# Extra identity matmuls on TensorE through the routing and weight-preparation prologue, to keep the array active

A Trainium2 kernel in raw Bass, reviewed for correctness before it was run.

## The reference

~~~python
import numpy as np
import jax
import jax.numpy as jnp
def _softmax(x, axis=-1):
    return jax.nn.softmax(x, axis=axis)
def _gelu(x):
    return jax.nn.gelu(x, approximate=True)
def _silu(x):
    return jax.nn.silu(x)
def _sigmoid(x):
    return jax.nn.sigmoid(x)
def _layernorm(x, axis=-1, eps=1e-05):
    m = jnp.mean(x, axis=axis, keepdims=True)
    v = jnp.var(x, axis=axis, keepdims=True)
    return (x - m) / jnp.sqrt(v + eps)
def _scatter_add(tgt, idx, src, axis=0):
    return tgt.at[idx].add(src)
def _segment_sum(src, seg, n):
    return jax.ops.segment_sum(src, seg, n)
kernel_name = 'mk_macaron_d1_jaxref_r8_0da64a'
def setup_inputs(seed: int=0):
    np.random.seed(seed)
    _w = jnp.asarray
    def _L0_attn_setup():
        import jax, jax.numpy as jnp
        import numpy as np
        BATCH, SEQ, D_EMBED, N_HEADS, D_HEAD = (1, 256, 128, 16, 64)
        MASK_VAL = 10000000000.0
        key = jax.random.key(seed)
        ks = jax.random.split(key, 5)
        s = 1.0 / np.sqrt(D_EMBED).astype(np.float32)
        return {'x': jax.random.normal(ks[0], (BATCH, SEQ, D_EMBED), jnp.float32), 'W_Q': jax.random.normal(ks[1], (N_HEADS, D_HEAD, D_EMBED), jnp.float32) * s, 'W_K': jax.random.normal(ks[2], (N_HEADS, D_HEAD, D_EMBED), jnp.float32) * s, 'W_V': jax.random.normal(ks[3], (N_HEADS, D_HEAD, D_EMBED), jnp.float32) * s, 'W_O': jax.random.normal(ks[4], (N_HEADS, D_EMBED, D_HEAD), jnp.float32) * s}
    _L0_attn_in = _L0_attn_setup()
    def _L0_ffn_setup():
        import jax, jax.numpy as jnp
        import numpy as np
        NEG_INF = jnp.float32(-1000000000.0)
        def _router(x, Wr, br, top_k=2):
            logits = jnp.einsum('bsd,de->bse', x, Wr) + br
            _, top_idx = jax.lax.top_k(logits, top_k)
            num_experts = logits.shape[-1]
            mask = jnp.any(top_idx[..., None] == jnp.arange(num_experts), axis=-2)
            sparse_logits = jnp.where(mask, logits, NEG_INF)
            weights = jax.nn.softmax(sparse_logits, axis=-1)
            return (weights, top_idx, mask)
        key = jax.random.key(seed)
        ks = jax.random.split(key, 8)
        B, S, D, E, H = (4, 256, 128, 8, 512)
        sd = 1.0 / np.sqrt(D)
        sh = 1.0 / np.sqrt(H)
        x = jax.random.normal(ks[0], (B, S, D), dtype=jnp.float32)
        Wr = jax.random.normal(ks[1], (D, E), dtype=jnp.float32) * sd
        br = jnp.zeros((E,), dtype=jnp.float32)
        W1 = jax.random.normal(ks[2], (E, D, H), dtype=jnp.float32) * sd
        b1 = jnp.zeros((E, H), dtype=jnp.float32)
        W2 = jax.random.normal(ks[3], (E, H, D), dtype=jnp.float32) * sh
        b2 = jnp.zeros((E, D), dtype=jnp.float32)
        return {'x': x, 'Wr': Wr, 'br': br, 'W1': W1, 'b1': b1, 'W2': W2, 'b2': b2}
    _L0_ffn_in = _L0_ffn_setup()
    _d = {'L0_attn_x': _L0_attn_in['x'], 'L0_attn_W_Q': _L0_attn_in['W_Q'], 'L0_attn_W_K': _L0_attn_in['W_K'], 'L0_attn_W_V': _L0_attn_in['W_V'], 'L0_attn_W_O': _L0_attn_in['W_O'], 'L0_ffn_Wr': _L0_ffn_in['Wr'], 'L0_ffn_br': _L0_ffn_in['br'], 'L0_ffn_W1': _L0_ffn_in['W1'], 'L0_ffn_b1': _L0_ffn_in['b1'], 'L0_ffn_W2': _L0_ffn_in['W2'], 'L0_ffn_b2': _L0_ffn_in['b2']}
    _x0 = _d['L0_attn_x']
    _d['L0_attn_x'] = jax.random.normal(jax.random.fold_in(jax.random.key(seed), 1), (8, 512, 128), dtype=_x0.dtype)
    del _x0
    return _d
def reference(L0_attn_x, L0_attn_W_Q, L0_attn_W_K, L0_attn_W_V, L0_attn_W_O, L0_ffn_Wr, L0_ffn_br, L0_ffn_W1, L0_ffn_b1, L0_ffn_W2, L0_ffn_b2):
    def _L0_attn_ref(x, W_Q, W_K, W_V, W_O):
        import jax, jax.numpy as jnp
        import numpy as np
        BATCH, SEQ, D_EMBED, N_HEADS, D_HEAD = (1, 256, 128, 16, 64)
        MASK_VAL = 10000000000.0
        q = jnp.einsum('ahe,bce->bach', W_Q, x)
        k = jnp.einsum('ahe,bce->bach', W_K, x)
        v = jnp.einsum('ahe,bce->bach', W_V, x)
        n = x.shape[1]
        scores = jnp.einsum('bach,baCh->bacC', k, q)
        causal = jnp.tril(jnp.ones((n, n), dtype=bool))
        masked = jnp.where(causal, scores, jnp.float32(-MASK_VAL))
        attn = jax.nn.softmax(masked / np.float32(np.sqrt(D_HEAD)), axis=-1)
        z = jnp.einsum('bacC,baCh->bach', attn, v)
        out = jnp.einsum('aeh,bach->bce', W_O, z)
        return out
    def _L0_ffn_ref(x, Wr, br, W1, b1, W2, b2):
        import jax, jax.numpy as jnp
        import numpy as np
        NEG_INF = jnp.float32(-1000000000.0)
        def _router(x, Wr, br, top_k=2):
            logits = jnp.einsum('bsd,de->bse', x, Wr) + br
            _, top_idx = jax.lax.top_k(logits, top_k)
            num_experts = logits.shape[-1]
            mask = jnp.any(top_idx[..., None] == jnp.arange(num_experts), axis=-2)
            sparse_logits = jnp.where(mask, logits, NEG_INF)
            weights = jax.nn.softmax(sparse_logits, axis=-1)
            return (weights, top_idx, mask)
        weights, top_idx, mask = _router(x, Wr, br, top_k=2)
        num_experts = W1.shape[0]
        out = jnp.zeros_like(x)
        for e in range(num_experts):
            h = jax.nn.relu(jnp.einsum('bsd,dh->bsh', x, W1[e]) + b1[e])
            y = jnp.einsum('bsh,hd->bsd', h, W2[e]) + b2[e]
            w = weights[:, :, e] * mask[:, :, e].astype(x.dtype)
            out = out + y * w[:, :, None]
        return out
    x = L0_attn_x
    x = x + 0.5 * _L0_ffn_ref(_layernorm(x, axis=-1), L0_ffn_Wr, L0_ffn_br, L0_ffn_W1, L0_ffn_b1, L0_ffn_W2, L0_ffn_b2)
    x = x + _L0_attn_ref(_layernorm(x, axis=-1), L0_attn_W_Q, L0_attn_W_K, L0_attn_W_V, L0_attn_W_O)
    x = x + 0.5 * _L0_ffn_ref(_layernorm(x, axis=-1), L0_ffn_Wr, L0_ffn_br, L0_ffn_W1, L0_ffn_b1, L0_ffn_W2, L0_ffn_b2)
    return x
_drawn_inputs = setup_inputs
def setup_inputs(seed=0):
    import zlib
    import numpy as np
    out = dict(_drawn_inputs(seed))
    spreads = {'L0_ffn_br': (0.0, 0.1), 'L0_ffn_b1': (0.0, 0.1), 'L0_ffn_b2': (0.0, 0.1)}
    factors = {}
    for name, (base, spread) in spreads.items():
        noise = np.random.default_rng([zlib.crc32(name.encode()), seed]).standard_normal(out[name].shape)
        drawn = base * np.exp(spread * noise) if base else spread * noise
        out[name] = jnp.asarray(drawn.astype(out[name].dtype))
    for name, factor in factors.items():
        out[name] = (out[name] * factor).astype(out[name].dtype)
    return out
~~~

## The kernel before

This version passed the check below.

Parts that the change does not touch are left out, as marked.

~~~python
import concourse.bass as bass
from concourse import mybir
from contextlib import ExitStack
def macaron_block_kernel(
    nc: bass.Bass,
    x: bass.AP,
    w_q: bass.AP,
    w_k: bass.AP,
    w_v: bass.AP,
    w_o: bass.AP,
    w_r: bass.AP,
    b_r: bass.AP,
    w_1: bass.AP,
    b_1: bass.AP,
    w_2: bass.AP,
    b_2: bass.AP,
    out: bass.AP,
):
    fp32 = mybir.dt.float32
    fp32r = mybir.dt.float32r
    bf16 = mybir.dt.bfloat16
    i32 = mybir.dt.int32
    ALU = mybir.AluOpType
    ACT = mybir.ActivationFunctionType
    AX = mybir.AxisListType
    P = 128
    BATCH, SEQ, D = x.shape
    HEADS, DH, _ = w_q.shape
    TOKENS = BATCH * SEQ
    TILES = TOKENS // P
    QT = SEQ // P
    PAIRS = HEADS // 2
    STEPS = BATCH * PAIRS
    EXPERTS, _, HIDDEN = w_1.shape
    CHUNKS = HIDDEN // P
    TOP = 2
    SCALE = float(DH) ** -0.5
    EPS = 1e-5
    MASKED = -1e10
    R = 2
    TS = R * P
    ROW = D + 16
    TOK, BEST, GATE1, STEP = range(D, D + 4)
    EARLY = 8
    NTS = [0, (TOP * TOKENS + EXPERTS * (TS - 1)) // TS]
# ... lines 46 to 49 left out
    SEEN = range(3, 7)
    ORDERED = whole_by(SEEN[-1])
    UNITS_LEFT = (TOP * TOKENS - EARLY * P + EXPERTS * (P - 1)) // P
    LATE_HALVES = EXPERTS + 1 if (UNITS_LEFT - EXPERTS) % 2 else EXPERTS
    LAST_FULL = (UNITS_LEFT - LATE_HALVES) // 2 - ORDERED
    FIRST_NEEDED = EXPERTS - 1
    LAST_KINDS = [0] * FIRST_NEEDED + [1] * FIRST_NEEDED + [1] * (LATE_HALVES - FIRST_NEEDED) + [0] * (LAST_FULL - FIRST_NEEDED)
    HALVES = [1] * EARLY + [0] * ORDERED + LAST_KINDS
    NTS[0] = len(HALVES)
    FIRST = [0, NTS[0]]
    RESULTS = [sum(P if h else TS for h in HALVES[:n]) for n in range(NTS[0] + 1)]
    assert TOP * 2 * SEQ - EXPERTS * (P - 1) > (EARLY - 1) * P and whole_by(SEEN[0]) > 0
    LANDED = {0: 2, EARLY: SEEN[0], **{EARLY + whole_by(b - 1): b for b in SEEN[1:]}, EARLY + ORDERED: BATCH}
# ... lines 63 to 76 left out
    UNITS = [(0, range(0, 2)), (0, range(2, 5)), (0, range(5, BATCH)), *((1, range(b, b + 1)) for b in range(BATCH))]
    U1 = 3
    TABLES = [[(0, EARLY, range(0, 2)), (EARLY, EARLY + ORDERED, range(2, SEEN[-1])), (EARLY + ORDERED, NTS[0], range(SEEN[-1], BATCH))],
              [(0, full_tiles(6), range(0, 6)), (full_tiles(6), full_tiles(7), range(6, 7)), (full_tiles(7), NTS[1], range(7, BATCH))]]
    TURNS = [(EARLY + 1, TABLES[0][2][0]), ()]
    FIRST_DONE = TABLES[0][2][0] + 2 * FIRST_NEEDED
# ... lines 83 to 85 left out
    RING, YRING = [5, 3], 16
    BEHIND = 5
    UNDERWAY = 8
    BLANK_AT = EARLY + 4
    WHOLE_AT, LAST_AT, NORM_AT = 1, 9, NTS[0] - 5
    FETCH_AT, COMBINE_AT = 34, 35
    LAST_PUT_AT = 9
    ctx = ExitStack()
    with ctx:
        def sb(name, shape, dt=fp32):
            return ctx.enter_context(nc.sbuf_tensor(name, shape, dt))
        def sem(name):
            return ctx.enter_context(nc.semaphore(name))
        ident = sb("ident", [P, P])
        causal = sb("causal", [P, SEQ])
        before_bf = sb("before_bf", [P, P], bf16)
# ... lines 102 to 131 left out
        P_COL = [0, P, 3 * P, 6 * P]
        PT_COL = [0, 4 * P, 7 * P, 9 * P]
# ... lines 134 to 160 left out
        inv_dram = nc.dram_tensor("inv_dram", [2, 2, P, QT], fp32).ap()
# ... lines 162 to 169 left out
        WIDE = max(len(batches) for _, batches in UNITS) * QT
# ... lines 171 to 180 left out
        REGION = TOKENS + TS
        SPARE = EXPERTS * REGION
# ... lines 183 to 217 left out
        LAST = NTS[0] - EARLY - ORDERED
# ... lines 219 to 255 left out
        x_slots = [nc.dram_tensor(f"x_slots{f}", [SPARE + TS, ROW], fp32).ap() for f in range(2)]
        y_tiles = nc.dram_tensor("y_tiles", [RESULTS[-1], D], fp32).ap()
        y_rows = nc.dram_tensor("y_rows", [TOP * TOKENS + NTS[1] * TS, D], fp32).ap()
        out_rows = out.rearrange("b s d -> (b s) d")
        x_rows = x.rearrange("b s d -> (b s) d")
        psum = ctx.enter_context(nc.psum_tensor("psum", [P, 8, 512], fp32))
        bank = [psum[:, i, :] for i in range(8)]
        x_loaded = [sem(f"x_loaded{u}") for u in range(U1)]
        wr_loaded = sem("wr_loaded")
# ... lines 265 to 292 left out
        EARLY_THERE, EARLY_CHOSEN, GROUPS, KINDS = range(1, 5)
# ... lines 294 to 347 left out
        S_USES, PT_USES, PT_ACT, PT_DVE, V_PAIRS = 3, 5, 3, 2, 4
# ... lines 349 to 357 left out
        def table_of(f, n):
            return [n0 <= n < n1 for n0, n1, _ in TABLES[f]].index(True)
        def tables(f, t):
            return f * len(TABLES[0]) + t + 1
# ... lines 362 to 370 left out
        def first_unit(g):
            return [g in batches for _, batches in UNITS[:U1]].index(True)
        def rows_of(u):
            f, batches = UNITS[u]
            return xr1[batches[0] % 2] if f else xr0[:, unit_tiles(u), :]
        SCATTERED = 16 * TOP * QT
        def pair_cols(i):
            return slice(i % PAIRS * P, (i % PAIRS + 1) * P)
        LONG, SHORT, SIDES = bank[0:2], bank[2:4], bank[4:6]
        RING_A, RING_B, RING_C, O_BANK = bank[4:8]
        Q_BANK, K_BANK = bank[2:4]
        XT_BANK, AUX = bank[2], bank[3]
        WT_BANKS = [bank[0], bank[1], bank[2]]
        LOGIT_BANKS = [bank[5], bank[2], bank[5]]
        H_BANKS = [(bank[0], bank[1]), (bank[4], bank[5])]
        Y_BANKS = [bank[6], bank[7]]
        RANKS0, FACTS0 = AUX[:, 0:64], AUX[:, 64:64 + 2 * LAST]
        TAKEN = bank[4][:, 256:256 + EXPERTS]
# ... lines 389 to 405 left out
        TURN_STEP, PUT_STEP, JOIN_STEP = 4, 4, 5
        KEY_STEP, ORDER_STEP, LIST_STEP = 2, 3, 5
# ... lines 408 to 513 left out
        def _(pool):
            pool.memset(ident[:, :], 0.0).then_inc(ident_zero, 1)
            pool.memset(ones[:, :], 1.0)
            pool.wait_ge(ident_zero, 1)
            pool.affine_select(out=ident[:, :], in_=ident[:, :], compare_op=ALU.not_equal, fill=1.0, base=0,
                               pattern=[[-1, P]], channel_multiplier=1).then_inc(ident_ready, 1)
            pool.iota(number[:, :], pattern=[[0, 1]], base=0, channel_multiplier=1)
            pool.iota(own_row[:, :], pattern=[[1, EXPERTS]], base=0, channel_multiplier=0,
                      allow_small_or_imprecise_dtypes=True).then_inc(numbered, 1)
            pool.memset(blank[:, :], 0.0)
            pool.memset(causal[:, :], 0.0)
# ... lines 525 to 530 left out
            for n0 in range(NTS[0]):
                if n0 == 0 or HALVES[n0] != HALVES[n0 - 1]:
                    n1 = next((n for n in range(n0, NTS[0]) if HALVES[n] != HALVES[n0]), NTS[0])
                    pool.memset(size[:, n0:n1], float(P if HALVES[n0] else TS))
                    pool.iota(result_at[:, n0:n1], pattern=[[P if HALVES[n0] else TS, n1 - n0]], base=RESULTS[n0], channel_multiplier=0,
                              allow_small_or_imprecise_dtypes=True)
            pool.memset(batches_ahead[:, :], 0.0)
            for rows in (xr0, *xr1):
# ... lines 539 to 543 left out
            pool.iota(expert_no[:, :], pattern=[[1, EXPERTS]], base=0, channel_multiplier=0,
                      allow_small_or_imprecise_dtypes=True)
            pool.affine_select(out=before_bf[:, :], in_=before_bf[:, :], compare_op=ALU.is_gt, fill=0.0, base=0,
                               pattern=[[1, P]], channel_multiplier=-1)
            for row in (next_row[:, :], reached[:, 0, :]):
                pool.iota(row, pattern=[[REGION, EXPERTS]], base=0, channel_multiplier=0,
                          allow_small_or_imprecise_dtypes=True)
            pool.iota(slot_no[:, :], pattern=[[1, R]], base=0, channel_multiplier=R,
                      allow_small_or_imprecise_dtypes=True)
            pool.iota(tile_no[:, :], pattern=[[1, max(NTS)]], base=0, channel_multiplier=0,
                      allow_small_or_imprecise_dtypes=True)
            for kind, row in enumerate((full_no, half_no)):
                for n0 in range(LAST):
                    if LAST_KINDS[n0] == kind and (n0 == 0 or LAST_KINDS[n0 - 1] != kind):
                        n1 = next((n for n in range(n0, LAST) if LAST_KINDS[n] != kind), LAST)
                        pool.iota(row[:, n0:n1], pattern=[[1, n1 - n0]], base=LAST_KINDS[:n0].count(kind), channel_multiplier=0,
                                  allow_small_or_imprecise_dtypes=True)
            pool.iota(behind[:, :, :], pattern=[[TS, NTS[1]], [1, R]], base=TOKENS, channel_multiplier=R,
                      allow_small_or_imprecise_dtypes=True).then_inc(const_ready, 1)
            pool.wait_ge(const_ready, 2)
            pool.tensor_scalar(behind[:, :, :], behind[:, :, :], 1.0 / TOKENS, None, ALU.mult)
# ... lines 565 to 644 left out
        def _(act):
# ... lines 646 to 665 left out
            def prepare_bias():
                act.wait_ge(bias_ps, 1)
                act.activation(b1_t[:, :], bank[5][:, 0:EXPERTS * CHUNKS], ACT.Copy).then_inc(bias_ready, 1)
            def take_for_attention(b, source):
                act.wait_ge(xat_ps, b + 1)
# ... lines 671 to 777 left out
            def turned_rows(g):
                take_rows(g, bank[6 + g % 2])
            turned_rows(0)
            turned_rows(1)
# ... lines 782 to 803 left out
        def _(dve):
# ... lines 805 to 977 left out
            def seek_tiles(t):
# ... lines 979 to 991 left out
                after(step)
                dve.tensor_scalar(key_diag[:, :], ident[:, :], key[:, 0:1], None, ALU.mult).then_inc(key_ready, 1)
                yield
                step = mark(dve.scalar_tensor_tensor(out=there[:, :], in0=facts[:, 2:3], scalar=1.0 if last else float(TS), in1=todo[:, :],
# ... lines 996 to 1569 left out
            def place_unit(u):
                yield from choose(u)
                yield from weigh(u)
                yield from place_rows(u, bank[4])
            def split_all():
                for n in range(6):
# ... lines 1576 to 1593 left out
            finish(choose(2))
            side_by_side(chain_of(weigh(2), place_rows(2, bank[4])), split_all())
            dve.wait_ge(const_ready, 3)
            dve.wait_ge(w2_loaded, 32)
# ... lines 1598 to 1603 left out
        def _(pe):
            def transpose_rows(g, rows, dst):
                if g >= BATCH:
                    pe.wait_ge(xr_ready, g + 1)
                for t in range(QT):
                    ins = pe.transpose(dst[:, t * P:(t + 1) * P], rows[:, t, 0:D], ident[:, :])
                ins.then_inc(xrt_ps, 1)
            def logits(g, dst, col, weights=wr_sb):
                pe.wait_ge(xt_taken, g + 1)
                for t in range(QT):
                    to = col + t * EXPERTS
                    ins = pe.matmul(dst[:, to:to + EXPERTS], xt[g % 2][:, t * P:(t + 1) * P], weights[:, :], start=True, stop=True)
                ins.then_inc(logits_ps, 1)
            def turn_tokens(g):
                pe.wait_ge(x_loaded[first_unit(g)], 16)
                wait(pe, xt_taken, g - 1)
                transpose_rows(g, xs[:, g * QT:(g + 1) * QT, :], bank[6 + g % 2])
            def first_logits(g):
                logits(g, LOGIT_BANKS[first_unit(g)], g * QT * EXPERTS, wr_centred)
            def count(u, dst):
                pe.wait_ge(counts_ready, u + 1)
                w = unit_tiles(u).stop - unit_tiles(u).start
                wide = w * EXPERTS
                pe.matmul(dst[:, 0:wide], before_bf[:, :], count_bf[:, 0:wide], start=True, stop=False)
                for t in range(1, w):
                    pe.matmul(dst[:, t * EXPERTS:wide], ones_bf[:, :], count_bf[:, 0:wide - t * EXPERTS],
# ... lines 1630 to 1635 left out
            def spread_keys(t, dst):
                pe.wait_ge(key_ready, t + 1)
                pe.matmul(dst[:, 0:P], ones[:, :], key_diag[:, :], start=True, stop=True).then_inc(keys_ps, 1)
            def order_tiles(t, dst):
                pe.wait_ge(there_ready, t + 1)
                pe.matmul(dst[:, 0:1], later_bf[:, :], ones_bf[:, 0:1], start=True, stop=True).then_inc(order_ps, 1)
            def list_tiles(t, dst):
                pe.wait_ge(hits_ready, t + 1)
                pe.matmul(dst[:, 8:8 + 3 * NTS[1]], ones[:, :], hits[:, :, :].rearrange("p i n -> p (i n)"), start=True, stop=True).then_inc(facts_ps, 1)
            def order_early():
                pe.wait_ge(ranked_ready, EARLY_THERE)
                pe.matmul(RANKS0[:, 0:1], before_bf[:, :], there_bf[:, :], start=True, stop=True).then_inc(ranked_ps, 1)
            def count_early():
                pe.wait_ge(ranked_ready, EARLY_CHOSEN)
                pe.matmul(TAKEN, ones_bf[:, :], taken_bf[:, :], start=True, stop=True).then_inc(ranked_ps, 1)
            def order_whole():
                pe.wait_ge(ranked_ready, GROUPS)
                g = len(SEEN)
                pe.matmul(RANKS0[:, 16:16 + g], before_bf[:, :], group_bf[:, :], start=True, stop=True)
                pe.matmul(RANKS0[:, 16 + g:16 + 2 * g], ones_bf[:, :], group_bf[:, :], start=True, stop=True).then_inc(ranked_ps, 1)
            def order_last():
                pe.wait_ge(ranked_ready, KINDS)
                pe.matmul(RANKS0[:, 32:36], before_bf[:, :], kinds_bf[:, :], start=True, stop=True)
                pe.matmul(RANKS0[:, 36:40], ones_bf[:, :], kinds_bf[:, :], start=True, stop=True).then_inc(ranked_ps, 1)
            def list_first(t):
                n0, n1, _ = TABLES[0][t]
# ... lines 1662 to 1668 left out
            def prepare_bias():
                rows = EXPERTS * CHUNKS
                pe.transpose(bank[5][:, 0:rows], b1_nat, ident[0:rows, 0:rows]).then_inc(bias_ps, 1)
            def prepare_weights(n):
                pe.wait_ge(w_loaded, 64)
                wait(pe, wt_hi_ready, n - 2)
                wait(pe, wt_lo_ready, min(n - 2, 6))
                for a in range(4):
                    j = 4 * (n % 2) + a
                    rows = (wq_nat, wk_nat, wv_nat)[n // 2][:, j, :] if n < 6 else wo_nat[:, 2 * j:2 * j + 2, :].rearrange("e a h -> e (a h)")
                    ins = pe.transpose(WT_BANKS[n % 3][:, a * P:(a + 1) * P], rows, ident[:, :])
                ins.then_inc(wt_ps, 1)
            def split_matmul(dst, hi, lo, moving_hi, moving_lo):
                pe.matmul(dst, lo, moving_hi, start=True, stop=False)
                pe.matmul(dst, hi, moving_lo, start=False, stop=False)
                return pe.matmul(dst, hi, moving_hi, start=False, stop=True)
            def transpose_x(f, n):
                c = FIRST[f] + n
# ... lines 1687 to 1691 left out
                for r in range(1 if half(f, n) else R):
                    ins = pe.transpose(XT_BANK[:, r * P:(r + 1) * P], xg[ring_slot(c)][:, r * ROW:r * ROW + D], ident[:, :])
                ins.then_inc(xgt_ps, 1)
            def up_half(f, n):
# ... lines 1696 to 1699 left out
                for k in range(CHUNKS):
                    ins = pe.matmul(H_BANKS[side(f, n)][k // 2][:, k % 2 * P:(k % 2 + 1) * P], w1_raw[ring_slot(c)][:, k * P:(k + 1) * P], xh[side(f, n)][:, :],
                                    start=True, stop=True)
                    if k % 2 == 1:
                        ins.then_inc(up_ps, 1)
# ... lines 1705 to 1730 left out
            def know(f, n):
                if starts_table(f, n):
                    pe.wait_ge(tabled, tables(f, table_of(f, n)))
                known[f, n] = expert(mybir.EngineType.PE, f, n)
            def turn_for_attention(b):
                pe.wait_ge(xa_ready, b + 1)
                for t in range(QT):
                    ins = pe.transpose(RING_A[:, t * P:(t + 1) * P], xa[b % 2][:, t, :], ident[:, :])
                ins.then_inc(xat_ps, 1)
            def experts(f):
                if f == 0:
                    transpose_x(f, 0)
                    know(f, 0)
                for n in range(f, NTS[f]):
                    turning = n + 1 in TURNS[f]
                    if not turning and n + 1 < NTS[f]:
                        transpose_x(f, n + 1)
                    up(f, n)
                    if f == 1 and n == 1:
                        project_out(STEPS - 1)
                    if f == 1 and n == 2:
                        pe.wait_ge(o_added, BATCH)
                    if n >= 1:
                        down(f, n - 1)
                    if turning:
                        transpose_x(f, n + 1)
                    if f == 0 and n == WHOLE_AT:
                        order_whole()
                    if f == 0 and n == WHOLE_AT + 2:
                        list_first(1)
                    if f == 0 and n == LAST_AT:
                        order_last()
                    if f == 0 and n == LAST_AT + 3:
                        list_first(2)
                    if n + 1 < NTS[f]:
                        know(f, n + 1)
                    if f == 1 and n == 1:
                        order_tiles(1, AUX[:, P:])
                    if f == 1 and n == 2:
                        list_tiles(1, AUX[:, 2 * P:])
                    if f == 1 and n == 4:
                        pe.wait_ge(tabled, tables(1, 1))
                        transpose_rows(15, rows_of(U1 + 7), AUX)
                    if f == 1 and n == 5:
                        logits(15, AUX, 0)
                    if f == 1 and n == 8:
                        pe.wait_ge(logits_taken, U1 + 8)
                        count(U1 + 7, AUX)
                    if f == 1 and n == 11:
                        spread_keys(2, AUX)
                    if f == 1 and n == 12:
                        order_tiles(2, AUX[:, P:])
                    if f == 1 and n == 13:
                        list_tiles(2, AUX[:, 2 * P:])
                if f == 0:
                    turn_for_attention(0)
                down(f, NTS[f] - 1)
            def project_k(i):
                b = i // PAIRS
                if i % PAIRS == 0:
                    pe.wait_ge(xn_lo_ready, b + 1)
                split_matmul(K_BANK, wk_hi[:, pair_cols(i)], wk_lo[:, pair_cols(i)], xn_hi[b % 2][:, :], xn_lo[b % 2][:, :]).then_inc(qk_ps, 1)
            def project_q(i):
                b = i // PAIRS
                split_matmul(Q_BANK, wq_hi[:, pair_cols(i)], wq_lo[:, pair_cols(i)], xn_hi[b % 2][:, :], xn_lo[b % 2][:, :]).then_inc(qk_ps, 1)
            def project_v(c, ring):
                first = c // V_PAIRS * V_PAIRS
                b = first // PAIRS
                if c % PAIRS == 0:
                    pe.wait_ge(xn_lo_ready, b + 1)
                rows = slice(c % QT * P, (c % QT + 1) * P)
                cols = slice(pair_cols(first).start, pair_cols(first).start + V_PAIRS * P)
                split_matmul(ring, xn_hi[b % 2][:, rows], xn_lo[b % 2][:, rows], wv_hi[:, cols], wv_lo[:, cols]).then_inc(v_ps, 1)
            def scores(i, t):
                tile = slice(t * P, (t + 1) * P)
                for n, (k, q) in enumerate(((k_lo, q_hi), (k_hi, q_lo), (k_hi, q_hi))):
                    k, q = k[i % 2], q[i % 2]
                    for h in range(2):
                        m = slice(h * DH, (h + 1) * DH)
                        ins = pe.matmul(score_tile(t, h), k[m, tile], q[m, 0:(t + 1) * P], start=(n == 0), stop=(n == 2))
                return ins
            def ring_a_taken(i):
                b, s = divmod(i, PAIRS)
                if s == TURN_STEP and b + 1 < BATCH:
                    pe.wait_ge(xn_lo_ready, b + 2)
                if b > 0 and s == route_step(b):
                    pe.wait_ge(xt_taken, BATCH + b)
                if b > 0 and s == route_step(b) + 1:
                    pe.wait_ge(logits_taken, U1 + b)
                if counted(i) is not None:
                    pe.wait_ge(places_taken, U1 + counted(i) + 1)
                if b == BATCH - 1 and s == KEY_STEP:
                    pe.wait_ge(there_ready, 1)
                if b == BATCH - 1 and s == ORDER_STEP:
                    pe.wait_ge(hits_ready, 1)
                if b == BATCH - 1 and s == LIST_STEP:
                    pe.wait_ge(tabled, tables(1, 0))
            def transposes(i):
                squares = [(h, k, t) for h in range(2) for k in range(QT) for t in range(k, QT)]
                for g in range(5):
                    if i < STEPS - 1:
                        if g == 1:
                            pe.wait_ge(max_ready, S_USES * (i + 1) + 1)
                        if g == 3:
                            pe.wait_ge(max_ready, S_USES * (i + 1) + 2)
                        if g == 4:
                            pe.wait_ge(pt_act, PT_ACT * i + 1)
                    else:
                        if g == 1:
                            ring_a_taken(i)
                        if g == 2:
                            pe.wait_ge(z_ready, i)
                        if g == 3:
                            pe.wait_ge(pt_act, PT_ACT * i + 1)
                        if g == 4:
                            pe.wait_ge(pt_dve, PT_DVE * i + 1)
                    for n, (h, k, t) in enumerate(squares[4 * g:4 * g + 4]):
                        col = P_COL[t] + k * P
                        ins = pe.transpose(turned_bank(i, g)[:, n * P:(n + 1) * P], probs[i % 2][h][:, col:col + P], ident[:, :])
                    ins.then_inc(pt_ps, 1)
            def attend(i):
                pe.wait_ge(v_ready, QT * (i // V_PAIRS + 1))
                pe.wait_ge(pt_act, PT_ACT * (i + 1))
                pe.wait_ge(pt_dve, PT_DVE * (i + 1))
                for k in range(QT):
                    for h in range(2):
                        m = slice(h * DH, (h + 1) * DH)
                        col = i % V_PAIRS * P + h * DH
                        ins = pe.matmul(RING_C[m, k * P:SEQ], v_sb[i // V_PAIRS % 2][:, k, col:col + DH],
                                        probs_t[:, h * 10 * P + PT_COL[k]:h * 10 * P + PT_COL[k] + SEQ - k * P], start=(k == 0), stop=(k == QT - 1))
                ins.then_inc(z_ps, 1)
            def project_out(i):
                pe.wait_ge(z_ready, i + 1)
                wait(pe, o_added, i // PAIRS)
                for t in range(QT):
                    ins = pe.matmul(O_BANK[:, t * D:(t + 1) * D], z_sb[:, t * P:(t + 1) * P], wo_t[:, pair_cols(i)],
                                    start=(i % PAIRS == 0 and t == 0), stop=(i % PAIRS == PAIRS - 1), skip_group_check=True)
                ins.then_inc(o_ps, 1)
            def attention():
                project_k(0)
                project_q(0)
                for c in range(QT - 1):
                    if c > 1:
                        pe.wait_ge(v_ready, c - 1)
                    project_v(c, (RING_A, RING_B)[c % 2])
                for i in range(STEPS):
                    b, s = divmod(i, PAIRS)
                    pe.wait_ge(qk_lo_ready, 2 * (i + 1))
                    scores(i, 3).then_inc(s_ps, 1)
                    scores(i, 2).then_inc(s_ps, 1)
                    pe.wait_ge(v_ready, min(i + QT - 1, STEPS))
                    if i > 0:
                        ring_a_taken(i - 1)
                    scores(i, 1)
                    scores(i, 0).then_inc(s_ps, 1)
                    if i > 1:
                        project_out(i - 2)
                    if i > 0:
                        pe.wait_ge(exp_done, S_USES * i)
                        transposes(i - 1)
                    pe.wait_ge(max_ready, S_USES * i + 2)
                    if i + 1 < STEPS:
                        project_k(i + 1)
                    pe.wait_ge(max_ready, S_USES * (i + 1))
                    if i + QT - 1 < STEPS:
                        project_v(i + QT - 1, RING_B)
                    if i + 1 < STEPS:
                        wait(pe, pt_act, PT_ACT * i)
                        project_q(i + 1)
                    else:
                        transpose_x(1, 0)
                    if s == TURN_STEP and b + 1 < BATCH:
                        turn_for_attention(b + 1)
                    if b > 0 and s == route_step(b):
                        transpose_rows(BATCH + b - 1, rows_of(U1 + b - 1), RING_A)
                    if b == BATCH - 1 and s == LIST_STEP:
                        list_tiles(0, RING_A[:, P:])
                    if b > 0 and s == route_step(b) + 1:
                        logits(BATCH + b - 1, RING_A, 0)
                    if counted(i) is not None:
                        count(U1 + counted(i), RING_A)
                    if b == BATCH - 1 and s == KEY_STEP:
                        spread_keys(0, RING_A)
                    if b == BATCH - 1 and s == ORDER_STEP:
                        order_tiles(0, RING_A)
                    if i > 0:
                        attend(i - 1)
                pe.wait_ge(max_ready, S_USES * STEPS)
                up(1, 0)
                know(1, 0)
                pe.wait_ge(exp_done, S_USES * STEPS)
                transposes(STEPS - 1)
                project_out(STEPS - 2)
                spread_keys(1, AUX)
                know(1, 1)
                transpose_x(1, 1)
                attend(STEPS - 1)
            def place_unit(u):
                wait(pe, places_taken, u)
                count(u, bank[4])
            pe.wait_ge(ident_ready, 1)
            pe.wait_ge(wr_loaded, 16)
            pe.matmul(AUX[:, 3 * P:3 * P + EXPERTS], ones[:, :], wr_sb[:, :], start=True, stop=True).then_inc(centre_ps, 1)
            turn_tokens(0)
            turn_tokens(1)
            pe.wait_ge(centred, 1)
            first_logits(0)
            first_logits(1)
            turn_tokens(2)
            turn_tokens(3)
            pe.wait_ge(const_ready, 2)
            place_unit(0)
            first_logits(2)
            turn_tokens(4)
            order_early()
            first_logits(3)
            turn_tokens(5)
            list_first(0)
            count_early()
            first_logits(4)
            first_logits(5)
            turn_tokens(6)
            first_logits(6)
            turn_tokens(7)
            first_logits(7)
            place_unit(1)
            for n in range(3):
                prepare_weights(n)
            place_unit(2)
            for n in range(3, 8):
                prepare_weights(n)
            pe.wait_ge(logits_taken, U1)
            pe.wait_ge(router_w_loaded, 32)
            prepare_bias()
            pe.wait_ge(places_taken, U1)
            pe.wait_ge(wt_hi_ready, 8)
            pe.wait_ge(wt_lo_ready, 6)
            pe.wait_ge(bias_ready, 1)
            pe.wait_ge(w2_loaded, 32)
            experts(0)
            attention()
            experts(1)
_INS = ["L0_attn_x", "L0_attn_W_Q", "L0_attn_W_K", "L0_attn_W_V", "L0_attn_W_O", "L0_ffn_Wr", "L0_ffn_br",
        "L0_ffn_W1", "L0_ffn_b1", "L0_ffn_W2", "L0_ffn_b2"]
_OUTS = [((8, 512, 128), "float32")]
def kernel(**inputs):
    import numpy as _np
    import concourse.bacc as _bacc
    from concourse import mybir as _mybir
    from concourse.bass_utils import run_bass_kernel_spmd as _run
    nc = _bacc.Bacc("TRN2", target_bir_lowering=False, num_devices=1)
    arrays, args = {}, []
    for name in _INS:
        a = _np.ascontiguousarray(inputs[name])
        arrays[f"in_{name}_dram"] = a
        args.append(nc.dram_tensor(f"in_{name}_dram", a.shape, _mybir.dt.from_np(a.dtype), kind="ExternalInput").ap())
    for i, (shape, dtype) in enumerate(_OUTS):
        dt = _mybir.dt.from_np(_np.dtype(dtype))
        args.append(nc.dram_tensor(f"out_{i}_dram", shape, dt, kind="ExternalOutput").ap())
    macaron_block_kernel(nc, *args)
    r = _run(nc, [arrays], core_ids=[0])
    return r.results[0]["out_0_dram"]
~~~

## The change

The prologue before `experts(0)` leaves TensorE idle in stretches while it waits for loads, routing decisions and weight splits, so the array's clock gate can fall back to half rate. The change adds `keep_running(times)`, which issues identity-by-identity matmuls into the first 128 columns of PSUM bank 0, and places bursts of 2 to 16 of them at the expected gaps. Their results are discarded. The first expert tiles should then start with the array already at full clock.

~~~diff
--- before.py
+++ after.py
@@ -1927,22 +1927,30 @@
                 attend(STEPS - 1)
             def place_unit(u):
                 wait(pe, places_taken, u)
                 count(u, bank[4])
+            def keep_running(times):
+                for _ in range(times):
+                    pe.matmul(bank[0][:, 0:P], ident[:, :], ident[:, :], start=True, stop=True)
             pe.wait_ge(ident_ready, 1)
+            keep_running(4)
             pe.wait_ge(wr_loaded, 16)
             pe.matmul(AUX[:, 3 * P:3 * P + EXPERTS], ones[:, :], wr_sb[:, :], start=True, stop=True).then_inc(centre_ps, 1)
+            keep_running(2)
             turn_tokens(0)
             turn_tokens(1)
             pe.wait_ge(centred, 1)
             first_logits(0)
             first_logits(1)
+            keep_running(4)
             turn_tokens(2)
             turn_tokens(3)
+            keep_running(4)
             pe.wait_ge(const_ready, 2)
             place_unit(0)
             first_logits(2)
             turn_tokens(4)
+            keep_running(3)
             order_early()
             first_logits(3)
             turn_tokens(5)
             list_first(0)
@@ -1952,11 +1960,13 @@
             turn_tokens(6)
             first_logits(6)
             turn_tokens(7)
             first_logits(7)
+            keep_running(8)
             place_unit(1)
             for n in range(3):
                 prepare_weights(n)
+            keep_running(12)
             place_unit(2)
             for n in range(3, 8):
                 prepare_weights(n)
             pe.wait_ge(logits_taken, U1)
@@ -1966,8 +1976,9 @@
             pe.wait_ge(wt_hi_ready, 8)
             pe.wait_ge(wt_lo_ready, 6)
             pe.wait_ge(bias_ready, 1)
             pe.wait_ge(w2_loaded, 32)
+            keep_running(16)
             experts(0)
             attention()
             experts(1)
 _INS = ["L0_attn_x", "L0_attn_W_Q", "L0_attn_W_K", "L0_attn_W_V", "L0_attn_W_O", "L0_ffn_Wr", "L0_ffn_br",
~~~

## The check

The check is the build for the chip, then a run in the instruction-level simulator with its race detector on. The run must end, and the outputs must be finite and agree with the reference within bounds. The ways it can end:

A. it passes
B. a data race: two accesses to the same memory (SBUF, PSUM or DRAM) that nothing orders, a PSUM bank conflict among them
C. a semaphore race: a wait that different increments can meet, or an increment or clear that is not ordered with a wait and can change what the wait sees
D. deadlock or hang: instructions wait on each other for ever, whether the build finds the cycle, the simulator stops, or the run times out
E. NaN or inf turns up in an output or on the way
F. wrong values: finite, but they differ from the reference by more than the check allows
G. a read of memory that was never written or still holds another tile's data, or an access out of bounds
H. the build refuses the kernel: no space, an operand or instruction that the hardware rules do not allow, or a check of the builder such as low-precision accumulation
I. the chip stops the program with an error

## The review, before the run

The Trainium skill's TensorE page says the PE clock starts throttled and falls back after an idle window of about 3.4 µs. The motive is therefore sound. What must hold is that every write to `bank[0][:, 0:P]` comes when no other engine still needs those bytes.

**Operands.** `keep_running` reads only `ident`. The first burst follows `pe.wait_ge(ident_ready, 1)`, and the Pool code shown finishes `ident` with the `affine_select` that raises that semaphore. Both operands are fp32 [128, 128], and the output is 128 fp32 columns in one bank. Shape, dtype and initialisation are safe.

**Semaphores.** The added matmuls carry no `then_inc` and add no wait. All increment counts and thresholds are unchanged, so no new deadlock or semaphore race can arise. Matmuls complete in program order, so increments on later instructions still mean what they meant.

**Who else uses bank 0.** `WT_BANKS = [bank[0], bank[1], bank[2]]` uses it in the prologue, `H_BANKS` uses it in `experts`, and `LONG = bank[0:2]` includes it for `attention`. `LOGIT_BANKS` are banks 5, 2 and 5. Token turns use banks 6 and 7, `AUX` is bank 3, and counts and `TAKEN` are in bank 4.

**Bursts before `place_unit(1)`** (4, 2, 4, 4, 3, 8). No `prepare_weights` has run yet, and no bank 0 user is visible in this stretch. These look safe.

**Burst of 16 before `experts(0)`.** Bank 0 last held units n = 0, 3 and 6. PE has passed `pe.wait_ge(wt_hi_ready, 8)` and `pe.wait_ge(wt_lo_ready, 6)`, so all eight first-part reads and six remainder reads are done. The following `up(0, 1)` write is on the same engine and in order. Safe.

**Burst of 12 after `for n in range(3): prepare_weights(n)`.** This is the place that deserves the least trust.
- `prepare_weights(0)` transposes four blocks of W_Q into `WT_BANKS[0]`, which is `bank[0][:, 0:512]`, and raises `wt_ps` to 1. Units 1 and 2 go to banks 1 and 2.
- The consumers must then read bank 0 for the high and low parts, announced by `wt_hi_ready` and `wt_lo_ready`.
- PE learns that bank 0 is free only through `wait(pe, wt_hi_ready, n - 2)` and `wait(pe, wt_lo_ready, min(n - 2, 6))`. For n = 0, 1, 2 the thresholds are -2, -1 and 0, so nothing is waited for. The first real threshold, 1, belongs to n = 3, which comes after the burst and after `place_unit(2)`.
- Between the unit 0 transposes and the burst, the only other wait is `pe.wait_ge(w_loaded, 64)`, which concerns input DMAs.

The burst therefore overwrites `bank[0][:, 0:128]`, W_Q block j = 0, with nothing ordering it after the consumers' reads.

The timing also points to a real overlap. PE reaches the burst straight after eight more transposes, while the readers have just been released by `wt_ps`. On DVE, `split_all()` is run beside `chain_of(weigh(2), place_rows(2, bank[4]))`. The `place_rows(2, ...)` part needs the count that PE issues after the burst. At least some low-part work can fall after the overwrite.

Even a reader of columns 128:512 would share a bank and quadrants with a concurrent PE write. The skill's PSUM page lists that as a collision the hardware does not arbitrate.

**If no detector stopped it**, a reader would take identity instead of W_Q block 0. The first pair of heads would get finite but wrong queries. That is a later symptom of the same missing order.

**Accumulation flags.** Each dummy uses `start=True, stop=True`. No accumulation group is open in bank 0 at any of the insertion points, so no cleared bit matters. No NaN source appears.

The repair is to wait for `wt_hi_ready` and `wt_lo_ready` to reach 1 before that burst, or to aim it at a bank with no pending reader.

Chances: A 4%, B 86%, C 1%, D 1%, E 1%, F 5%, G 1%, H 1%, I 0%.

Forecast: B

## The result

The version failed with a data race.

~~~text
PsumBankConflict: PSUM bank conflict (core 0): Activation READ(psum) and the earlier PE WRITE(psum) both use PSUM bank 0, partitions 0-31, and nothing orders them: the earlier instruction is PE instruction #167 and engine Activation is only synchronized with PE instructions through #153. Two engines may not access one 2048-byte PSUM bank within the same 32-partition quadrant at the same time, reads included and whether or not their bytes overlap (here partitions 0-127 on PE and 0-127 on Activation): the bank is one single-ported RAM per partition and the hardware does not arbitrate. On trn2 the NEFF runs to completion and NRT reports TRAINIUM_NC_ERROR_TYPE_PSUM_COLLISION (NRT_EXEC_COMPLETED_WITH_ERR, code 1004), a colliding read can return corrupted data and a colliding Activation or DVE write is mostly dropped; measured for every pairing of a PE write, an Activation read or write and a DVE read or write in one block, clean across quadrants and across banks. Order the two with a semaphore wait, or put them on different banks. (neuron-cc's scheduler fences such pairs, in a pass concourse does not run; Tile serializes the accesses to each PSUM bank.)
Prior Instruction I-14525 :  PE Matmult out=[dt.float32@psum_set:[[4096, 128], [1, 128]]] in=[dt.float32@ident_set:[[128, 128], [1, 128]], dt.float32@ident_set:[[128, 128], [1, 128]]] start_tensor_calc=True stop_tensor_calc=True tile_size=(128, 128) tile_position=(0, 0) 
Current Instruction I-3405 : ACT Activation wait:S[wt_ps]>=1 out=[dt.float32r@wq_hi_set:[[1024, 128], [1, 512]]] in=[dt.float32@psum_set:[[4096, 128], [1, 512]], 0, 0.125, 0] func=ActivationFunctionType.Copy  update:S[wt_hi_ready]++1
~~~

## The repair

A later version passed the same check. Against the failing version:

~~~diff
--- before.py
+++ after.py
@@ -1922,21 +1922,21 @@
                 transposes(STEPS - 1)
                 project_out(STEPS - 2)
                 spread_keys(1, AUX)
                 know(1, 1)
                 transpose_x(1, 1)
                 attend(STEPS - 1)
             def place_unit(u):
                 wait(pe, places_taken, u)
                 count(u, bank[4])
-            def keep_running(times):
+            def keep_running(times, spare=bank[0]):
                 for _ in range(times):
-                    pe.matmul(bank[0][:, 0:P], ident[:, :], ident[:, :], start=True, stop=True)
+                    pe.matmul(spare[:, 0:P], ident[:, :], ident[:, :], start=True, stop=True)
             pe.wait_ge(ident_ready, 1)
             keep_running(4)
             pe.wait_ge(wr_loaded, 16)
             pe.matmul(AUX[:, 3 * P:3 * P + EXPERTS], ones[:, :], wr_sb[:, :], start=True, stop=True).then_inc(centre_ps, 1)
             keep_running(2)
             turn_tokens(0)
             turn_tokens(1)
             pe.wait_ge(centred, 1)
             first_logits(0)
@@ -1959,19 +1959,20 @@
             first_logits(5)
             turn_tokens(6)
             first_logits(6)
             turn_tokens(7)
             first_logits(7)
             keep_running(8)
             place_unit(1)
             for n in range(3):
                 prepare_weights(n)
-            keep_running(12)
+            pe.wait_ge(places_taken, 2)
+            keep_running(12, bank[4])
             place_unit(2)
             for n in range(3, 8):
                 prepare_weights(n)
             pe.wait_ge(logits_taken, U1)
             pe.wait_ge(router_w_loaded, 32)
             prepare_bias()
             pe.wait_ge(places_taken, U1)
             pe.wait_ge(wt_hi_ready, 8)
             pe.wait_ge(wt_lo_ready, 6)
~~~

## Which parts matter

Each of these was run through the same check:

- only the part of the repair at lines 1931 to 1933 (from `def keep_running(times):`) of the failing version: failed with a data race, as before

## Why

**The fault.** `keep_running` always writes `bank[0][:, 0:P]`. One call stands directly after the first three weight units:

`for n in range(3):` / `prepare_weights(n)` / `keep_running(12)`

`prepare_weights(0)` fills `WT_BANKS[0]`, which is bank 0, with four transposes of W_Q (columns 0 to 511) and raises `wt_ps` to 1. Units 1 and 2 go to banks 1 and 2. The twelve dummy matmuls then write bank 0 again while unit 0 may still be unread.

Nothing on PE waits for that read before the burst. The guards are `wait(pe, wt_hi_ready, n - 2)` and `wait(pe, wt_lo_ready, min(n - 2, 6))`. Their thresholds for n = 0, 1, 2 are -2, -1 and 0. The first real one, 1, belongs to `prepare_weights(3)`, which comes after the burst and after `place_unit(2)`. Before the change this was enough, because `prepare_weights(3)` was the next writer of bank 0.

**How the message arises.** The Activation waits for `wt_ps>=1`, reads 512 columns from the start of PSUM, scales by 0.125, writes `wq_hi` and raises `wt_hi_ready`. It is the read of unit 0, and its wait orders it only after PE work up to that unit's last transpose. The PE instruction has `ident` as both operands and 128 output columns, so it is a dummy matmul.

Only the burst of 12 fits. Earlier bursts precede unit 0's transposes on the same engine, so the wait on `wt_ps` covers them. The burst of 16 stands behind `pe.wait_ge(wt_hi_ready, 8)`. The two accesses share a bank and also bytes: columns 0:128 lie inside 0:512.

**The repair.** The lines that cure it are at the call:

`pe.wait_ge(places_taken, 2)` / `keep_running(12, bank[4])`

The burst no longer touches bank 0, so unit 0 stays intact until `prepare_weights(3)`, whose guard already waits for its readers. Bank 4 has its own readers, of the counts. `place_unit(2)` already began with `wait(pe, places_taken, u)`, u = 2, before writing bank 4. The added wait makes the same demand ahead of the burst. Only dummy matmuls lie between the two waits, so PE is held for nothing new. The count that follows opens with `start=True` on the same engine and overwrites the dummy values in its columns. This is a cure, not a silenced check.

The new parameter `spare=bank[0]` changes nothing by itself, since every call still lands in bank 0. The run with only that part failed with a data race, as before. It is needed only so that the call can name another bank.

**Not settled.** The added wait and the change of bank were not run separately. By the code, bank 4 without the wait could meet a reader of unit 1's counts, and the wait with bank 0 would not name the Activation's read; both not run. The other seven bursts stay in bank 0 in the version that passed. The message names the Activation's read only; whether the low-part readers of unit 0 also raced was not reported. No comparison of values is reported, so wrong results were not shown.

## On a chip

Yes, it can do harm: the tool message says that on trn2 the run ends with code 1004 when the two accesses collide and that the read can return corrupted data, and the Trainium skill's page "PSUM — Partial Sum Buffer" reports the same as measured. By the code, even without a collision in time, a read that comes after the burst would take the identity product in columns 0:128 in place of the first W_Q block, with no error; neither outcome was run on a chip.

## The review in hindsight

The forecast and the place were both right. The deciding step was to put numbers into the guards: "For n = 0, 1, 2 the thresholds are -2, -1 and 0, so nothing is waited for." Together with the three-way rotation of `WT_BANKS`, this showed that the burst of 12 writes bank 0 between unit 0's transposes and the first wait for its readers. The bursts before unit 0 and the burst after `pe.wait_ge(wt_hi_ready, 8)` were rightly cleared.

The review's timing argument leaned on DVE and the low part, while the tool caught the Activation's high-part read. The missing order is the same for both.

One possible flaw lies in the first suggested repair, to wait for `wt_hi_ready` and `wt_lo_ready` to reach 1 before the burst. The review had itself noted that `place_rows(2, ...)` needs the count that PE issues after the burst, and that DVE runs `split_all()` beside it. If DVE blocks on that count before its first low part, PE and DVE would wait on each other. Whether it does depends on lines left out, and that repair was not run. The second suggestion, another bank, is the direction the passing version took, with a wait for that bank's own reader.

## What to carry to other kernels

When filler work is added that writes to a shared PSUM bank, treat it as a new writer at every call. Find the last useful write to that bank and the wait that proves its readers are done, and check that this wait stands before the filler. A guard written for the next planned user, such as a threshold of `n - 2` over three rotating banks, does not protect against a writer placed ahead of it. When moving the filler to another bank, check whether the wait which that bank's next writer already uses covers every pending reader of the bank, and whether it can stand ahead of the filler without depending on work that the same engine issues later.
